# A change to a kernel

A Trainium2 kernel in Tile for eight cores. Each change is traced through the code before it is run; then its result is given, and at the end why.

## The inputs

From the reference program:

~~~python
kernel_name = 'mk_conv_preact_d1_conv_nchw256_r2_e9e849'
_drawn_inputs = setup_float32
def setup_float32(seed: int=0):
    np.random.seed(seed)
    _w = jnp.asarray
    def _rec_inputs():
        import jax
        import jax.numpy as jnp
        _gk = jax.random.key(0)
        x = -8.268e-05 + 0.9999 * jax.random.normal(jax.random.fold_in(_gk, 1), (4, 128, 112, 112), jnp.float32)
        return x
    x = _rec_inputs()
    def _L0_conv_setup():
        import jax, jax.numpy as jnp
        import numpy as np
        WS = 7
        HEADS = 8
        SHIFT = WS // 2
        key = jax.random.key(0)
        k1, k2, k3 = jax.random.split(key, 3)
        B, C, H, W = (4, 128, 112, 112)
        x = jax.random.normal(k1, (B, C, H, W), dtype=jnp.float32)
        w_qkv = jax.random.normal(k2, (3 * C, C), dtype=jnp.float32) * (1.0 / np.sqrt(C))
        b_qkv = jax.random.normal(k3, (3 * C,), dtype=jnp.float32) * 0.02
        return {'x': x, 'w_qkv': w_qkv, 'b_qkv': b_qkv}
    _L0_conv_all = _L0_conv_setup()
    _L0_conv_in = {k: v for k, v in _L0_conv_all.items() if k in ('w_qkv', 'b_qkv')}
    del _L0_conv_all
    return {'x': x, 'L0_conv_w_qkv': _L0_conv_in['w_qkv'], 'L0_conv_b_qkv': _L0_conv_in['b_qkv']}
def setup_float32(seed=0):
    import zlib
    import numpy as np
    out = dict(_drawn_inputs(seed))
    spreads = {}
    factors = {}
    for name, (base, spread) in spreads.items():
        noise = np.random.default_rng([zlib.crc32(name.encode()), seed]).standard_normal(out[name].shape)
        drawn = base * np.exp(spread * noise) if base else spread * noise
        out[name] = jnp.asarray(drawn.astype(out[name].dtype))
    for name, factor in factors.items():
        out[name] = (out[name] * factor).astype(out[name].dtype)
    return out
def setup_inputs():
    return {k: jnp.asarray(v).astype(jnp.bfloat16) for k, v in setup_float32(0).items()}
~~~

## The kernel

This version passes the check below.

~~~python
from concourse import mybir, bass
from concourse.libnrt import ArmIdentity, logical_to_physical_core_id
from concourse.kernels.custom_comms.operand import get_peer_info
from concourse.masks import make_identity
BF = mybir.dt.bfloat16
F32 = mybir.dt.float32
ALU = mybir.AluOpType
ACTF = mybir.ActivationFunctionType
AX = mybir.AxisListType
ET = mybir.EngineType
B, C, H, W = 4, 128, 112, 112
NSTEP = 8
BLK = 784
N_ARMS = 256
def input_shard_spec():
    return {}
def _peer_pa(arm, r):
    lg = arm.logical - arm.logical % 8 + r
    phys = logical_to_physical_core_id(lg, arm.node_id_4, trn_type="TRN2")
    return ArmIdentity(arm.node_id_4 * 128 + phys, n=N_ARMS).pa
def _mask(src, dst):
    return get_peer_info(src, dst).peer_dma_mask
def exact(tc, nc, x, b, out, cst, wk, psP, psS, ident, mask8, wps_i, bqs, nmx):
    bvc = cst.tile([128, 1], BF, name="fbv")
    nc.sync.dma_start(out=bvc[:], in_=b[256:384].rearrange("(p o) -> p o", o=1))
    for i in range(B):
        wi = wps_i[i]
        bp = psP.tile([128, 392], F32, name="fbp", tag="p")
        nc.tensor.matmul(bp[:, 0:1], wi[:, 2, :], nmx[:, i, 0, 17:18], start=True, stop=False)
        nc.tensor.matmul(bp[:, 0:1], wi[:, 2, :], nmx[:, i, 1, 17:18], start=False, stop=True)
        vb = cst.tile([128, 1], F32, name=f"fvb{i}")
        nc.vector.tensor_tensor(out=vb[:], in0=bp[:, 0:1], in1=bvc[:], op=ALU.add)
        with tc.For_i(0, 16) as wr:
            ra = nc.sync.snap(wr * 7 + 3)
            rb = nc.sync.snap((wr * 7 + 7) % 112)
            xt = wk.tile([128, BLK + 8], BF, name="fx", bufs=1)
            yt = wk.tile([128, BLK + 8], BF, name="fy", bufs=1)
            nc.sync.dma_start(out=xt[:, 0:448], in_=x[i, :, bass.ds(ra, 4), :].rearrange("c h w -> c (h w)"))
            nc.sync.dma_start(out=xt[:, 448:784], in_=x[i, :, bass.ds(rb, 3), :].rearrange("c h w -> c (h w)"))
            nc.vector.tensor_copy(out=xt[:, 784:787], in_=xt[:, 0:3])
            for j in range(16):
                xv = xt[:, 3:787].rearrange("c (r j k) -> c j r k", r=7, k=7)[:, j]
                yv = yt[:, 3:787].rearrange("c (r j k) -> c j r k", r=7, k=7)[:, j]
                xw = wk.tile([128, 49], BF, name="fxw", bufs=1)
                nc.vector.tensor_copy(out=xw[:].rearrange("c (r k) -> c r k", k=7), in_=xv)
                qp = psP.tile([128, 392], F32, name="fqp", tag="p")
                nc.tensor.matmul(qp[:, 0:49], wi[:, 0, :], xw[:], start=True, stop=True)
                nc.tensor.matmul(qp[:, 49:98], wi[:, 1, :], xw[:], start=True, stop=True)
                nc.tensor.matmul(qp[0:49, 128:256], xw[:], wi[:, 2, :], start=True, stop=True)
                qs = wk.tile([128, 49], BF, name="fqs", bufs=1)
                nc.vector.tensor_scalar(out=qs[:], in0=qp[:, 0:49], scalar1=bqs[i], scalar2=None, op0=ALU.add)
                ks = wk.tile([128, 8, 49], BF, name="fks", bufs=1)
                nc.vector.tensor_tensor(out=ks[:], in0=qp[:, 49:98].unsqueeze(1).to_broadcast([128, 8, 49]), in1=mask8[:].unsqueeze(2).to_broadcast([128, 8, 49]), op=ALU.mult)
                vs = wk.tile([49, 128], BF, name="fvs", bufs=1)
                nc.vector.tensor_copy(out=vs[:], in_=qp[0:49, 128:256])
                S = psS.tile([128, 2, 512], F32, name="S")
                nc.tensor.matmul(S[0:49, 0, 0:392], qs[:], ks[:].rearrange("c h q -> c (h q)"), start=True, stop=True)
                sv = S[0:49, 0, 0:392].rearrange("q (h k) -> q h k", k=49)
                mx = wk.tile([49, 8], F32, name="fmx", bufs=1)
                nc.vector.tensor_reduce(out=mx[:], in_=sv, axis=AX.X, op=ALU.max)
                e = wk.tile([49, 8, 49], F32, name="fe", bufs=1)
                nc.vector.tensor_tensor(out=e[:], in0=sv, in1=mx[:].unsqueeze(2).to_broadcast([49, 8, 49]), op=ALU.subtract)
                nc.scalar.activation(out=e[:], in_=e[:], func=ACTF.Exp, scale=0.25)
                sm = wk.tile([49, 8], F32, name="fsm", bufs=1)
                nc.vector.tensor_reduce(out=sm[:], in_=e[:], axis=AX.X, op=ALU.add)
                nc.vector.reciprocal(out=sm[:], in_=sm[:])
                pn = wk.tile([49, 8, 49], BF, name="fpn", bufs=1)
                nc.vector.tensor_tensor(out=pn[:], in0=e[:], in1=sm[:].unsqueeze(2).to_broadcast([49, 8, 49]), op=ALU.mult)
                tp = psP.tile([128, 8, 50], BF, name="ftp", tag="p")
                for h in range(8):
                    nc.tensor.transpose(tp[0:49, h, 0:49], pn[:, h, :], ident[0:49, 0:49])
                pt = wk.tile([49, 8, 49], BF, name="fpt", bufs=1)
                nc.vector.tensor_copy(out=pt[:], in_=tp[0:49, :, 0:49])
                op = psP.tile([128, 128], F32, name="fop", tag="p")
                for h in range(8):
                    nc.tensor.matmul(op[0:49, h * 16:h * 16 + 16], pt[:, h, :], vs[:, h * 16:h * 16 + 16], start=True, stop=True)
                on = wk.tile([49, 128], BF, name="fon", bufs=1)
                nc.vector.tensor_copy(out=on[:], in_=op[0:49, :])
                yp = psP.tile([128, 50], BF, name="fyp", tag="p")
                nc.tensor.transpose(yp[:, 0:49], on[:], ident[0:49, 0:49])
                nc.vector.scalar_tensor_tensor(out=yv, in0=yp[:, 0:49].rearrange("c (r k) -> c r k", k=7), scalar=vb[:], in1=xv, op0=ALU.add, op1=ALU.add)
            nc.vector.tensor_copy(out=yt[:, 0:3], in_=yt[:, 784:787])
            nc.sync.dma_start(out=out[i, :, bass.ds(ra, 4), :].rearrange("c h w -> c (h w)"), in_=yt[:, 0:448])
            nc.sync.dma_start(out=out[i, :, bass.ds(rb, 3), :].rearrange("c h w -> c (h w)"), in_=yt[:, 448:784])
def kernel(tc, ins, outs):
    nc = tc.nc
    x, w, b = ins["x"], ins["L0_conv_w_qkv"], ins["L0_conv_b_qkv"]
    out = outs[0]
    from contextlib import ExitStack
    with ExitStack() as es, ExitStack() as es2:
        cst = es.enter_context(tc.sbuf_pool(name="cst", bufs=1))
        wk = es.enter_context(tc.sbuf_pool(name="wk", bufs=3))
        psS = es.enter_context(tc.psum_pool(name="psS", bufs=2))
        psO = es.enter_context(tc.psum_pool(name="psO", bufs=1))
        psP = es.enter_context(tc.psum_pool(name="psP", bufs=2))
        pid = nc.sync.partition_id()
        row0 = nc.sync.snap(pid * 14)
        roww = nc.sync.snap((pid * 14 + 14) % 112)
        xs = [[cst.tile([128, BLK + 8], BF, name=f"x{i}{j}") for j in range(2)] for i in range(B)]
        for i in range(B):
            nc.sync.dma_start(out=xs[i][0][:, 0:784], in_=x[i, :, bass.ds(row0 + 3, 7), :].rearrange("c h w -> c (h w)"))
            nc.sync.dma_start(out=xs[i][1][:, 0:448], in_=x[i, :, bass.ds(row0 + 10, 4), :].rearrange("c h w -> c (h w)"))
            nc.sync.dma_start(out=xs[i][1][:, 448:784], in_=x[i, :, bass.ds(roww, 3), :].rearrange("c h w -> c (h w)"))
        imgs = [[cst.tile([128, BLK], BF, name=f"img{s}_{q}")[:] for q in range(7)] for s in range(NSTEP - 1)]
        img7 = cst.tile([128, 7, BLK + 6], BF, name="img7")
        imgs.append([img7[:, q] for q in range(7)])
        recv = [cst.tile([16 if k == 0 else 48, 128], F32, name=f"recv{k}") for k in range(2)]
        es2.enter_context(tc.manual_schedule(engines={ET.PE, ET.Activation, ET.DVE, ET.Pool}))
        wraw = cst.tile([128, 3, 128], BF, name="wraw")
        nc.scalar.dma_start(out=wraw[:], in_=w[:, :].rearrange("(a o) c -> o a c", a=3))
        bqb = cst.tile([128, 1], BF, name="bqb")
        nc.scalar.dma_start(out=bqb[:], in_=b[0:128].rearrange("(p o) -> p o", o=1))
        bvt = cst.tile([1, 128], BF, name="bvt")
        nc.scalar.dma_start(out=bvt[:], in_=b[256:384].rearrange("(o p) -> o p", o=1))
        nc.scalar.preload_act_table(ACTF.Exp)
        ident = cst.tile([128, 128], BF, name="ident")
        make_identity(nc, ident[:])
        nmx = cst.tile([128, B, 2, 32], BF, name="nmx")
        e17 = cst.tile([1, 32], BF, name="e17")
        vblf = [cst.tile([113, 1088], BF, name=f"vblk{k}") for k in range(3)]
        vblk = [t[:].rearrange("p (a b c) -> p a b c", a=8, b=4) for t in vblf]
        ksb = [cst.tile([128, 8, 2, 64], BF, name=f"ks{k}") for k in range(3)]
        onb = [[cst.tile([128, 4, 8, 16], BF, name=f"on{i}{k}") for k in range(2)] for i in range(B)]
        ys = [cst.tile([128, BLK + 8], BF, name=f"y{s}") for s in range(NSTEP)]
        rd = cst.tile([113, 16, 4, 8], F32, name="rd")
        xws = [[cst.tile([128, 16, 64], BF, name=f"xw{i}{j}") for j in range(2)] for i in range(B)]
        mhalf = cst.tile([128, 4], F32, name="mhalf")
        nc.gpsimd.memset(mhalf[:], -0.5)
        nc.gpsimd.memset(nmx[:], 0.0)
        for k in range(3):
            nc.gpsimd.memset(ksb[k][:, :, :, 49:64], 0.0)
            nc.gpsimd.memset(vblf[k][:].bitcast(F32), 0.0)
        nc.gpsimd.memset(e17[:], 0.0)
        nc.gpsimd.memset(e17[:, 17:19], 1.0)
        Ob = [psO.tile([128, 512], F32, name=f"O{u}") for u in range(2)]
        for u in range(2):
            nc.vector.memset(Ob[u][:], 1.0)
        nc.gpsimd.memset(img7[:, :, BLK:], 1.0)
        nc.gpsimd.memset(ys[NSTEP - 1][:, BLK:], 1.0)
        mm = cst.tile([113, 2, 2], F32, name="mm")
        nc.vector.memset(mm[:, 1], 1.0)
        okm = cst.tile([113, 2], F32, name="okm")
        flg = cst.tile([1, 1], mybir.dt.int32, name="flg")
        onec = cst.tile([128, 1], BF, name="onec")
        nc.gpsimd.memset(onec[:], 1.0)
        g32 = cst.tile([128, 32], F32, name="g32")
        nc.vector.tensor_reduce(out=g32[:], in_=ident[:].rearrange("p (g j) -> p g j", j=4), axis=AX.X, op=ALU.add)
        gm = cst.tile([128, 32, 4], F32, name="gm")
        nc.vector.tensor_scalar(out=gm[:], in0=g32[:].unsqueeze(2).to_broadcast([128, 32, 4]), scalar1=1.0 / 32.0, scalar2=None, op0=ALU.mult)
        sel = []
        for n in (1, 3):
            if n == 1:
                sl = cst.tile([16, 1, 1, 3], F32, name="sel1")
                nc.vector.tensor_reduce(out=sl[:, 0, 0, 0:2], in_=ident[0:16, 0:16].rearrange("p (r s) -> p s r", s=2), axis=AX.X, op=ALU.add)
                nc.vector.tensor_scalar(out=sl[:, 0, 0, 2:3], in0=sl[:, 0, 0, 0:1], scalar1=-1.0, scalar2=None, op0=ALU.mult)
                sl = sl[:].rearrange("p a b c -> p (a b c)")
            else:
                sl = cst.tile([48, 3, 3], F32, name="sel3b")
                nc.vector.tensor_reduce(out=sl[:, :, 0:2], in_=ident[0:48, 0:48].rearrange("p (r i s) -> p i s r", i=3, s=2), axis=AX.X, op=ALU.add)
                nc.vector.tensor_scalar(out=sl[:, :, 2], in0=sl[:, :, 0], scalar1=-1.0, scalar2=None, op0=ALU.mult)
                sl = sl[:].rearrange("p a b -> p (a b)")
            sel.append(sl)
        mev = cst.tile([128, 1], F32, name="mev")
        mod = cst.tile([128, 1], F32, name="mod")
        idv = ident[:].rearrange("p (h e d) -> p h e d", e=2, d=16)
        nc.vector.tensor_reduce(out=mev[:], in_=idv[:, :, 0, :], axis=AX.XY, op=ALU.add)
        nc.vector.tensor_reduce(out=mod[:], in_=idv[:, :, 1, :], axis=AX.XY, op=ALU.add)
        mask8 = cst.tile([128, 8], F32, name="mask8")
        nc.vector.tensor_reduce(out=mask8[:], in_=ident[:].rearrange("p (h d) -> p h d", d=16), axis=AX.X, op=ALU.add)
        rows2 = cst.tile([128, 1], F32, name="rows2")
        nc.vector.tensor_reduce(out=rows2[:], in_=ident[:, 113:115], axis=AX.X, op=ALU.add)
        nrow = cst.tile([128, 1], F32, name="nrow")
        nc.vector.tensor_scalar(out=nrow[:], in0=ident[:, 114:115], scalar1=-1.0, scalar2=None, op0=ALU.mult)
        identx = cst.tile([128, 98], BF, name="identx")
        nc.vector.tensor_scalar(out=identx[:].rearrange("p (a q) -> p a q", a=2), in0=ident[:].rearrange("p (a q) -> p a q", a=2)[:, :, 0:49], scalar1=rows2[:], scalar2=None, op0=ALU.add)
        for i in range(B):
            for j in range(2):
                if i < 2:
                    nc.vector.memset(xws[i][j][:, :, 49:64], 0.0)
                else:
                    nc.scalar.mul(xws[i][j][:, :, 49:64], ident[:, 0:1].unsqueeze(2).to_broadcast([128, 16, 15]), 0.0)
        def mkxw(i, j, hf, eng):
            xt, xw = xs[i][j], xws[i][j]
            cp = nc.scalar.copy if eng == "A" else nc.gpsimd.tensor_copy
            if hf == 0:
                cp(out=xt[:, 784:787], in_=xt[:, 0:3])
            v = slice(hf * 8, hf * 8 + 8)
            cp(
                out=xw[:, v, 0:49].rearrange("c j (r k) -> c j r k", k=7),
                in_=xt[:, 3:787].rearrange("c (r j k) -> c j r k", r=7, k=7)[:, v],
            )
        cc = es2.enter_context(tc.collective(
            replica_groups=[list(range(8))],
            shared_outs=[t for im in imgs[:-1] for t in im] + [img7[:]] + [t[:] for t in recv],
            sems=2 * NSTEP + 2,
        ))
        ssem, rsem = cc.sems[:2 * NSTEP], cc.sems[2 * NSTEP:]
        mine = [cst.tile([2 if k == 0 else 6, 128], F32, name=f"mine{k}") for k in range(2)]
        def bstats(i, j, st):
            for q in range(2):
                nc.vector.bn_stats(out=st[:, j * 2 + q, :], in_=xs[i][j][:, q * 392:q * 392 + 392])
        def baggr(st, mv):
            nc.vector.bn_aggr(out=mv, in_=st)
            nc.vector.scalar_tensor_tensor(out=mv[:, 1:2], in0=mv[:, 0:1], scalar=mv[:, 0:1], in1=mv[:, 1:2], op0=ALU.mult, op1=ALU.add)
        def gmat(mv, dst, n):
            gps = Ob[0][:, 272:400]
            nc.tensor.matmul(gps[0:2 * n, :], mv, gm[:].rearrange("p g j -> p (g j)"), start=True, stop=True)
            nc.scalar.copy(out=dst, in_=gps[0:2 * n, :])
        sts = [cst.tile([128, 4, 6], F32, name=f"st{i}") for i in range(B)]
        mva = cst.tile([128, B, 2], F32, name="mva")
        mvs = [mva[:, i, :] for i in range(B)]
        def bcast(k):
            cc.remote_dma_broadcast_einops(recv[k][:], mine[k][:], remote_sem=rsem[k], repeat="R p f -> S (R p) f")
            cc.wait_inc(rsem[k], 16, acquire=[recv[k][:]])
        wps = psP.tile([128, 3, 128], BF, name="wps", tag="p")
        for a in range(3):
            nc.tensor.transpose(wps[:, a, :], wraw[:, a, :], ident[:])
        wT = cst.tile([128, 3, 128], BF, name="wT")
        nc.scalar.copy(out=wT[:], in_=wps[:])
        sacc = cst.tile([128, 8], F32, name="sacc")
        junk = cst.tile([128, 784], BF, name="junk")
        def astat(i, j, c, sq):
            if sq:
                nc.scalar.activation(out=junk[:], in_=xs[i][j][:, 0:784], func=ACTF.Square, scale=float(1568.0 ** -0.5), accum_out=sacc[:, c:c + 1])
            else:
                nc.scalar.activation(out=junk[:], in_=xs[i][j][:, 0:784], func=ACTF.Copy, scale=1.0 / 1568.0, accum_out=sacc[:, c:c + 1])
        bstats(0, 0, sts[0])
        bstats(0, 1, sts[0])
        baggr(sts[0][:], mvs[0])
        mkxw(0, 0, 0, "P")
        mkxw(0, 0, 1, "P")
        mkxw(0, 1, 0, "P")
        mkxw(0, 1, 1, "P")
        astat(1, 0, 0, False)
        astat(1, 0, 2, True)
        gmat(mvs[0], mine[0][:], 1)
        bcast(0)
        astat(1, 1, 1, False)
        astat(1, 1, 3, True)
        astat(3, 0, 4, False)
        astat(3, 0, 5, True)
        for k in range(3):
            vh = vblk[k].rearrange("p w g (e f) -> p (w g) e f", f=17)
            nc.vector.memset(vh[0:49, :, 0, 16:17], 1.0)
            nc.vector.memset(vh[64:113, :, 1, 16:17], 1.0)
        bstats(2, 0, sts[2])
        bstats(2, 1, sts[2])
        mkxw(1, 0, 0, "P")
        mkxw(1, 0, 1, "P")
        wps_i = {}
        bqs = {}
        bvf = {}
        rss = {}
        def fold_a(i0, n, rk):
            aps = Ob[1][:, 468:484]
            nc.tensor.matmul(aps[:, 0:3 * n], rk[:], sel[0 if n == 1 else 1], start=True, stop=True)
            av = aps[:, 0:3 * n].rearrange("p (n t) -> p n t", t=3)
            ms = cst.tile([128, n, 3], F32, name=f"ms{i0}")
            ve = cst.tile([128, n], F32, name=f"ve{i0}")
            nc.vector.tensor_copy(out=ms[:], in_=av)
            nmb = ms[:, :, 2:3].to_broadcast([128, n, 2])
            hi = nmx[:, i0:i0 + n, 0, 17:19]
            yield
            nc.vector.tensor_tensor(out=ve[:], in0=ms[:, :, 0], in1=ms[:, :, 2], op=ALU.mult)
            nc.vector.tensor_copy(out=hi, in_=nmb)
            yield
            nc.vector.tensor_tensor(out=ve[:], in0=ve[:], in1=ms[:, :, 1], op=ALU.add)
            nc.vector.tensor_tensor(out=nmx[:, i0:i0 + n, 1, 17:19], in0=nmb, in1=hi, op=ALU.subtract)
            yield
            nc.vector.tensor_scalar(out=ve[:], in0=ve[:], scalar1=0.0, scalar2=1e-5, op0=ALU.max, op1=ALU.add)
            rs = cst.tile([128, n], F32, name=f"rs{i0}")
            nc.gpsimd.tensor_tensor(out=rs[:], in0=ve[:], in1=mhalf[:, 0:n], op=ALU.pow)
            for q in range(n):
                rss[i0 + q] = rs[:, q:q + 1]
            yield
        def fold_w(i):
            wi = cst.tile([128, 3, 128], BF, name=f"wp{i}")
            nc.vector.tensor_scalar(out=wi[:], in0=wT[:], scalar1=rss[i], scalar2=None, op0=ALU.mult)
            wps_i[i] = wi
        fb = {}
        def pe_bias(i0, n):
            bps = Ob[0][:, 468:472]
            for q in range(n):
                wi = wps_i[i0 + q]
                nc.tensor.matmul(bps[:, q:q + 1], wi[:, 0, :], nmx[:, i0 + q, 0, 17:18], start=True, stop=False)
                nc.tensor.matmul(bps[:, q:q + 1], wi[:, 0, :], nmx[:, i0 + q, 1, 17:18], start=False, stop=True)
            bqi = cst.tile([128, n], F32, name=f"bq{i0}")
            nc.vector.tensor_tensor(out=bqi[:], in0=bps[:, 0:n], in1=bqb[:].to_broadcast([128, n]), op=ALU.add)
            for q in range(n):
                bqs[i0 + q] = bqi[:, q:q + 1]
        def pe_vbias(i, S):
            wi = wps_i[i]
            for v in range(2):
                bp, cs = S[96:128, v, 392:456], slice(64 * v, 64 * v + 64)
                nc.tensor.matmul(bp, nmx[:, i, 0, :], wi[:, 2, cs], start=True, stop=False)
                nc.tensor.matmul(bp, nmx[:, i, 1, :], wi[:, 2, cs], start=False, stop=False)
                nc.tensor.matmul(bp, e17[:], bvt[:, cs], start=False, stop=True)
            fb[i] = S
        def ev_vbias(i):
            bp = fb[i][96:128, :, 392:456]
            bft = cst.tile([128, 128], BF, name=f"bvf{i}")
            bf = bft[96:128, :].rearrange("p (v c) -> p v c", v=2)
            nc.vector.tensor_copy(out=bf, in_=bp)
            nc.vector.scalar_tensor_tensor(out=bf, in0=bf, scalar=nrow[96:128, :], in1=bp, op0=ALU.mult, op1=ALU.add)
            for k in range(2):
                nc.gpsimd.tensor_copy(out=onb[i][k][96:128].rearrange("p a h d -> p a (h d)"), in_=bft[96:128, :].unsqueeze(1).to_broadcast([32, 4, 128]))
        qss, kss, Ss, Es, pq = {}, {}, {}, {}, {}
        def xh_(h):
            s, hf = divmod(h, 2)
            i, j = divmod(s, 2)
            return i, xws[i][j][:, hf * 8:hf * 8 + 8]
        def pe_q(h):
            i, xh = xh_(h)
            qp = psP.tile([128, 392], F32, name="qp", tag="p")
            nc.tensor.matmul(qp[:], wps_i[i][:, 0, :], xh[:, :, 0:49], start=True, stop=True)
            pq[h, "q"] = qp
        def ev_q(h):
            i, xh = xh_(h)
            qs = wk.tile([128, 8, 49], BF, name="qs")
            nc.scalar.activation(out=qs[:].rearrange("c j q -> c (j q)"), in_=pq[h, "q"][:], func=ACTF.Identity, bias=bqs[i])
            qss[h] = qs
        def pe_k(h):
            i, xh = xh_(h)
            kp = psP.tile([128, 392], F32, name="kp", tag="p")
            nc.tensor.matmul(kp[:], wps_i[i][:, 1, :], xh[:, :, 0:49], start=True, stop=True)
            pq[h, "k"] = kp
        def ev_k(h):
            kc = wk.tile([128, 392], BF, name="kc")
            nc.scalar.copy(out=kc[:], in_=pq[h, "k"][:])
            kv = kc[:].rearrange("c (j q) -> c j q", q=49)
            pq[h, "kv"] = kv
        def ev_km(h):
            ks, kv = ksb[h % 3], pq[h, "kv"]
            eng = nc.vector if h < KMV else nc.gpsimd
            eng.tensor_scalar(out=ks[:, :, 0, 0:49], in0=kv, scalar1=mev[:], scalar2=None, op0=ALU.mult)
            eng.tensor_scalar(out=ks[:, :, 1, 0:49], in0=kv, scalar1=mod[:], scalar2=None, op0=ALU.mult)
        def pe_v(h):
            i, xh = xh_(h)
            vp = psP.tile([128, 4, 128], F32, name="vp", tag="p")
            for k in range(4):
                nc.tensor.matmul(vp[:, k, :], xh[:, 2 * k:2 * k + 2].rearrange("c e q -> c (e q)"), wps_i[i][:, 2, :], start=True, stop=True)
            pq[h, "v"] = vp
        def ev_v(h, n):
            vh = vblk[h % 3].rearrange("p (k t) g (e f) -> p k t g e f", t=2, f=17)
            vpv = pq[h, "v"][:].rearrange("p w (g e d) -> p w g e d", e=2, d=16)
            e, t = divmod(n, 2)
            nc.vector.tensor_copy(out=vh[64 * e:64 * e + 49, :, t, :, e, 0:16], in_=vpv[64 * t:64 * t + 49, :, :, e, :])
        def pe_S(h, u, vb=None):
            S = psS.tile([128, 2, 512], F32, name="S")
            if vb is not None:
                pe_vbias(vb, S)
            for v in range(NF(h, u)):
                nc.tensor.matmul(S[:, v, 0:392], ident[:], xh_(h)[1][:, :, 0:49], start=True, stop=True)
            ks, qs = ksb[h % 3][:].rearrange("c k e q -> c k (e q)"), qss[h]
            for k in range(8):
                for v in range(2):
                    g = u * 2 + v
                    nc.tensor.matmul(S[:, v, k * 49:k * 49 + 49], ks[32 * g:32 * g + 32, k, :], qs[32 * g:32 * g + 32, k, :], start=True, stop=True)
            Ss[h, u] = S
        def ev_S(h, u):
            if u == 0:
                Es[h] = wk.tile([113, 4, 8, 49], BF, name="E")
            nc.scalar.activation(out=Es[h][:, 2 * u:2 * u + 2].rearrange("p g j q -> p g (j q)"), in_=Ss[h, u][0:113, :, 0:392], func=ACTF.Exp, scale=0.25)
        def pe_O(h, u):
            E, vb = Es[h], vblk[h % 3]
            for k in range(4 * u, 4 * u + 4):
                for g in range(4):
                    o0 = (k // 2 - 2 * u) * 136 + g * 34
                    p0 = 64 * (k % 2)
                    nc.tensor.matmul(Ob[u][p0:p0 + 49, o0:o0 + 34], E[:, g, k, :], vb[:, k, g, :], start=True, stop=True)
        def ev_rec(h, u):
            ov = Ob[u][0:113, 0:272].rearrange("p (a h f) -> p a h f", h=8, f=17)
            nc.vector.reciprocal(out=rd[:, h, 2 * u:2 * u + 2], in_=ov[:, :, :, 16])
        def ev_mul(h, u):
            ov = Ob[u][0:113, 0:272].rearrange("p (a h f) -> p a h f", h=8, f=17)
            r = rd[:, h, 2 * u:2 * u + 2]
            nc.vector.tensor_tensor(out=onb[h // 4][h % 2][0:113, 2 * u:2 * u + 2], in0=ov[:, :, :, 0:16], in1=r.unsqueeze(3).to_broadcast([113, 2, 8, 16]), op=ALU.mult)
        def pe_T(h, u):
            i, xh = xh_(h)
            nc.tensor.matmul(Ob[u][:, 272:468], ident[:], xh[:, 4 * u:4 * u + 4, 0:49], start=True, stop=False, skip_group_check=True)
            for a in range(2):
                nc.tensor.matmul(Ob[u][:, 272 + a * 98:370 + a * 98], onb[h // 4][h % 2][0:115, 2 * u + a].rearrange("p h d -> p (h d)"), identx[0:115, :], start=False, stop=(a == 1), skip_group_check=True)
        def ev_T(h, u):
            s, hf = divmod(h, 2)
            yr = ys[s][:, 3:787].rearrange("c (r q) -> c r q", r=7)[:, :, hf * 56:hf * 56 + 56].rearrange("c r (j k) -> c j r k", k=7)[:, 4 * u:4 * u + 4]
            tv = Ob[u][:, 272:468].rearrange("c (w r k) -> c w r k", r=7, k=7)
            nc.scalar.copy(out=yr, in_=tv)
            if hf == 1 and u == 1:
                nc.scalar.copy(out=ys[s][:, 0:3], in_=ys[s][:, 784:787])
        def bits(m):
            return bin(m).count("1")
        def send(arm, s):
            r = arm.logical % 8
            if r:
                tgt = _peer_pa(arm, 0)
                nb = [bits(_mask(_peer_pa(arm, q), tgt)) for q in range(1, 8)]
                c = 1 if nb[r - 1] < max(nb) else 0
                n = BLK + 6 if s == NSTEP - 1 else BLK
                cc.remote_dma(imgs[s][r - 1], ys[s][:, 0:n], remote_sem=ssem[2 * s + c], pid=tgt.pnc, routing_id=tgt.rid, dma_engine_mask=_mask(arm.pa, tgt))
        NH = 2 * NSTEP
        def NF(h, u):
            return 1 if u == 0 else 0
        KMV = 6
        def ok(h):
            return 0 <= h < NH
        for _ in fold_a(0, 1, recv[0]):
            pass
        mkxw(1, 1, 0, "P")
        mkxw(1, 1, 1, "P")
        nc.vector.bn_stats(out=sts[3][:, 0, :], in_=xs[3][1][:, 0:392])
        fold_w(0)
        pe_bias(0, 1)
        nc.vector.bn_stats(out=sts[3][:, 1, :], in_=xs[3][1][:, 392:784])
        fa = None
        def step_fa():
            if fa is not None:
                next(fa, None)
        def guard(q, k, h0, h1):
            rv = rd[:, h0:h1].rearrange("p h a b -> p (h a b)")
            nc.vector.tensor_reduce(out=mm[:, q, k:k + 1], in_=rv, axis=AX.X, op=ALU.min if q else ALU.max)
        def guard(q, k, h0, h1):
            rv = rd[:, h0:h1].rearrange("p h a b -> p (h a b)")
            nc.vector.tensor_reduce(out=mm[:, q, k:k + 1], in_=rv, axis=AX.X, op=ALU.min if q else ALU.max)
        pe_k(0)
        ev_k(0)
        pe_q(0)
        ev_q(0)
        ev_km(0)
        pe_k(1)
        ev_k(1)
        baggr(sts[2][:], mvs[2])
        baggr(sts[3][:, 0:2, :], mvs[3])
        nc.vector.tensor_tensor(out=mvs[1], in0=sacc[:, 0:4:2], in1=sacc[:, 1:4:2], op=ALU.add)
        nc.vector.scalar_tensor_tensor(out=mvs[3], in0=mvs[3], scalar=0.5, in1=sacc[:, 4:6], op0=ALU.mult, op1=ALU.add)
        ev_km(1)
        pe_q(1)
        pe_S(0, 0)
        pe_S(0, 1)
        ev_S(0, 0)
        ev_q(1)
        gmat(mva[:, 1:4, :].rearrange("p i t -> p (i t)"), mine[1][:], 3)
        bcast(1)
        ev_S(0, 1)
        pe_v(0)
        for n in range(4):
            ev_v(0, n)
        pe_k(2)
        ev_k(2)
        pe_S(1, 0)
        ev_S(1, 0)
        ev_km(2)
        pe_S(1, 1, 0)
        ev_vbias(0)
        pe_q(2)
        ev_q(2)
        pe_v(1)
        pe_k(3)
        ev_S(1, 1)
        ev_k(3)
        for it in range(0, NH):
            if it >= 2 and it % 2 == 0:
                for arm in tc.SwitchCoreId([ET.Pool], n=N_ARMS):
                    send(arm, it // 2 - 1)
            pe_O(it, 0)
            pe_O(it, 1)
            if it == 0:
                fa = fold_a(1, 3, recv[1])
                step_fa()
            if ok(it + 1):
                for n in range(4):
                    ev_v(it + 1, n)
                    step_fa()
            if it == NH - 2:
                guard(0, 0, 0, NH - 2)
            for u in range(2):
                ev_rec(it, u)
                ev_mul(it, u)
            if it == NH - 1:
                guard(0, 1, NH - 2, NH)
                guard(1, 1, 0, NH)
                nc.vector.tensor_scalar(out=okm[:], in0=mm[:, 0], scalar1=1e25, scalar2=None, op0=ALU.is_le)
                nc.vector.scalar_tensor_tensor(out=ys[NSTEP - 1][0:113, BLK + 4:BLK + 6], in0=mm[:, 1], scalar=1e-25, in1=okm[:], op0=ALU.is_ge, op1=ALU.mult)
            if ok(it + 3):
                ev_km(it + 3)
            if it in (0, 2, 3):
                fold_w(max(it, 1))
            if it == 0:
                for i in (2, 3):
                    for j in range(2):
                        for hf in range(2):
                            mkxw(i, j, hf, "P")
            if ok(it + 3):
                pe_q(it + 3)
                ev_q(it + 3)
            if ok(it + 2):
                pe_S(it + 2, 0)
                ev_S(it + 2, 0)
                vb_i = {1: 1, 4: 2, 5: 3}.get(it)
                pe_S(it + 2, 1, vb_i)
                if vb_i:
                    ev_vbias(vb_i)
            if ok(it + 4) and it != 0:
                pe_k(it + 4)
                ev_k(it + 4)
            if ok(it + 2):
                pe_v(it + 2)
            for u in range(2):
                pe_T(it, u)
                ev_T(it, u)
            if it == 0:
                pe_bias(1, 1)
                pe_k(4)
                ev_k(4)
            if it == 3:
                pe_bias(2, 2)
            if ok(it + 2):
                ev_S(it + 2, 1)
        def store(s, r, src):
            i, j = divmod(s, 2)
            r0 = 14 * r + 7 * j + 3
            n0 = min(7, H - r0)
            nc.sync.dma_start(out=out[i, :, r0:r0 + n0, :].rearrange("c h w -> c (h w)"), in_=src[:, 0:n0 * 112])
            if n0 < 7:
                nc.sync.dma_start(out=out[i, :, 0:7 - n0, :].rearrange("c h w -> c (h w)"), in_=src[:, n0 * 112:784])
        for arm in tc.SwitchCoreId([ET.Pool, ET.SP], n=N_ARMS):
            send(arm, NSTEP - 1)
            if arm.logical % 8 == 0:
                cc.wait_entry_barrier(synchronizes=[])
                nb = [bits(_mask(_peer_pa(arm, q), arm.pa)) for q in range(1, 8)]
                far = [q for q in range(1, 8) if nb[q - 1] < max(nb)]
                near = [q for q in range(1, 8) if q not in far]
                for s in range(NSTEP):
                    for c, grp in enumerate((near, far)):
                        if grp:
                            cc.wait_inc(ssem[2 * s + c], sum(nb[q - 1] for q in grp), acquire=[imgs[s][q - 1] for q in grp])
                for s in range(NSTEP):
                    store(s, 0, ys[s])
                    for q in near + far:
                        store(s, q, imgs[s][q - 1])
        fps = psP.tile([128, 16], F32, name="fps", tag="p")
        nc.tensor.matmul(fps[0:1, 0:14], onec[:], img7[:, :, BLK + 4:BLK + 6], start=True, stop=True)
        nc.tensor.matmul(fps[0:1, 14:16], onec[:], ys[NSTEP - 1][:, BLK + 4:BLK + 6], start=True, stop=True)
        fmn = cst.tile([1, 1], F32, name="fmn")
        nc.vector.tensor_reduce(out=fmn[:], in_=fps[0:1, 0:16], axis=AX.X, op=ALU.min)
        nc.vector.tensor_scalar(out=flg[:], in0=fmn[:], scalar1=127.5, scalar2=None, op0=ALU.is_lt)
        es2.close()
        _, (fv,) = nc.values_load_multi_w_load_instructions(flg[:], engines=[ET.PE, ET.Activation, ET.DVE, ET.SP, ET.Pool], min_val=0, max_val=1, skip_runtime_bounds_check_because="the flag is the 0 or 1 of a compare")
        with tc.If(fv != 0):
            exact(tc, nc, x, b, out, cst, wk, psP, psS, ident, mask8, wps_i, bqs, nmx)
~~~

## The check

Each version is built for the chip and then run in the instruction-level simulator with its race detector on. The run must end, and the outputs must be finite and agree with the reference within bounds. A version can fail by a data race, a semaphore race, a deadlock, NaN or inf, wrong values, a read of memory that it has not written, or a refusal by the build. The simulator fills memory that was never written with NaN and refuses most reads of bytes that still belong to an earlier tile. Tile gives a tile its slot at its first write; tiles of one tag take their slots in the order in which the code first writes them, while other ready work may be reordered; a deadlock over slots is found when the kernel is built. The race detector takes semaphore waits and drains, with what follows from them, as order. Queue order serves between TensorE's matmuls and transposes, except in the row-tile case below; on another engine it does not order a compute instruction's write after an earlier compute instruction's read, whatever the distance. It also counts as data races, when nothing orders them, two engines on one PSUM bank and 32-partition quadrant, reads included; two matmuls from different row tiles of one tiling mode into one bank and quadrant; and two Pool instructions in which different Q7 cores both read or both write the same 16 partitions, the cores being counted from each operand's start partition. A wait on an engine's compute instruction covers its earlier compute instructions. Most reads of SBUF or PSUM bytes last written under another tensor's name are refused, padding included.

## Change 1, to the kernel above

~~~diff
--- before.py
+++ after.py
@@ -217,6 +217,10 @@
             nc.tensor.transpose(wps[:, a, :], wraw[:, a, :], ident[:])
         wT = cst.tile([128, 3, 128], BF, name="wT")
         nc.scalar.copy(out=wT[:], in_=wps[:])
+        def fill(n, c=384):
+            S = psS.tile([128, 2, 512], F32, name="S")
+            for _ in range(n):
+                nc.tensor.matmul(S[:, 0, 0:c], ident[:], wT[:].rearrange("c a o -> c (a o)")[:, 0:c], start=True, stop=True)
         sacc = cst.tile([128, 8], F32, name="sacc")
         junk = cst.tile([128, 784], BF, name="junk")
         def astat(i, j, c, sq):
@@ -233,7 +237,9 @@
         mkxw(0, 1, 1, "P")
         astat(1, 0, 0, False)
         astat(1, 0, 2, True)
+        fill(6)
         gmat(mvs[0], mine[0][:], 1)
+        fill(3)
         bcast(0)
         astat(1, 1, 1, False)
         astat(1, 1, 3, True)
@@ -384,9 +390,10 @@
             s, hf = divmod(h, 2)
             yr = ys[s][:, 3:787].rearrange("c (r q) -> c r q", r=7)[:, :, hf * 56:hf * 56 + 56].rearrange("c r (j k) -> c j r k", k=7)[:, 4 * u:4 * u + 4]
             tv = Ob[u][:, 272:468].rearrange("c (w r k) -> c w r k", r=7, k=7)
-            nc.scalar.copy(out=yr, in_=tv)
+            cp = nc.vector.tensor_copy if u == 1 and h < NH - 2 else nc.scalar.copy
+            cp(out=yr, in_=tv)
             if hf == 1 and u == 1:
-                nc.scalar.copy(out=ys[s][:, 0:3], in_=ys[s][:, 784:787])
+                cp(out=ys[s][:, 0:3], in_=ys[s][:, 784:787])
         def bits(m):
             return bin(m).count("1")
         def send(arm, s):
@@ -408,6 +415,7 @@
         mkxw(1, 1, 0, "P")
         mkxw(1, 1, 1, "P")
         nc.vector.bn_stats(out=sts[3][:, 0, :], in_=xs[3][1][:, 0:392])
+        fill(6)
         fold_w(0)
         pe_bias(0, 1)
         nc.vector.bn_stats(out=sts[3][:, 1, :], in_=xs[3][1][:, 392:784])
@@ -415,9 +423,6 @@
         def step_fa():
             if fa is not None:
                 next(fa, None)
-        def guard(q, k, h0, h1):
-            rv = rd[:, h0:h1].rearrange("p h a b -> p (h a b)")
-            nc.vector.tensor_reduce(out=mm[:, q, k:k + 1], in_=rv, axis=AX.X, op=ALU.min if q else ALU.max)
         def guard(q, k, h0, h1):
             rv = rd[:, h0:h1].rearrange("p h a b -> p (h a b)")
             nc.vector.tensor_reduce(out=mm[:, q, k:k + 1], in_=rv, axis=AX.X, op=ALU.min if q else ALU.max)
@@ -435,7 +440,8 @@
         ev_km(1)
         pe_q(1)
         pe_S(0, 0)
-        pe_S(0, 1)
+        pe_S(0, 1, 0)
+        ev_vbias(0)
         ev_S(0, 0)
         ev_q(1)
         gmat(mva[:, 1:4, :].rearrange("p i t -> p (i t)"), mine[1][:], 3)
@@ -449,30 +455,34 @@
         pe_S(1, 0)
         ev_S(1, 0)
         ev_km(2)
-        pe_S(1, 1, 0)
-        ev_vbias(0)
+        pe_O(0, 0)
+        pe_O(0, 1)
+        for u in range(2):
+            ev_rec(0, u)
+            ev_mul(0, u)
+        pe_S(1, 1)
         pe_q(2)
         ev_q(2)
         pe_v(1)
+        ev_S(1, 1)
+        fa = fold_a(1, 3, recv[1])
+        step_fa()
         pe_k(3)
-        ev_S(1, 1)
         ev_k(3)
         for it in range(0, NH):
+            if it:
+                pe_O(it, 0)
+                pe_O(it, 1)
+            if ok(it + 1):
+                for n in range(1 if it else 0, 4):
+                    ev_v(it + 1, n)
+                    step_fa()
             if it >= 2 and it % 2 == 0:
                 for arm in tc.SwitchCoreId([ET.Pool], n=N_ARMS):
                     send(arm, it // 2 - 1)
-            pe_O(it, 0)
-            pe_O(it, 1)
-            if it == 0:
-                fa = fold_a(1, 3, recv[1])
-                step_fa()
-            if ok(it + 1):
-                for n in range(4):
-                    ev_v(it + 1, n)
-                    step_fa()
             if it == NH - 2:
                 guard(0, 0, 0, NH - 2)
-            for u in range(2):
+            for u in range(2 if it else 0):
                 ev_rec(it, u)
                 ev_mul(it, u)
             if it == NH - 1:
@@ -506,6 +516,8 @@
                 pe_v(it + 2)
             for u in range(2):
                 pe_T(it, u)
+                if u and ok(it + 2):
+                    ev_v(it + 2, 0)
                 ev_T(it, u)
             if it == 0:
                 pe_bias(1, 1)
~~~

### Trace

1. Hunks in order.
 - `fill(n, c=384)` is new. It allocates a psS tile of tag `S` (two banks) and issues n matmuls from `ident` and `wT` into `S[:, 0, 0:384]`.
 - `fill(6)` and `fill(3)` go around the first `gmat`.
 - `ev_T` uses `nc.vector.tensor_copy` for u==1 and h<14, the wrap copy `ys[s][:, 0:3]` included.
 - `fill(6)` goes before `fold_w(0)`.
 - One of two identical `guard` definitions goes.
 - `pe_vbias(0)`/`ev_vbias(0)` move from S(1,1) to S(0,1), before `bcast(1)`.
 - `pe_O(0,*)`, `ev_rec(0,*)` and `ev_mul(0,*)` move to the prologue, as does the first `fold_a(1, 3, recv[1])` step.
 - The loop skips those for it=0, starts `ev_v` at n=1 for it>0, and puts the Pool `send` after `ev_v`.
 - `ev_v(it + 2, 0)` goes between `pe_T(it,1)` and `ev_T(it,1)`.

2. Fill operands. `wT` is [128,3,128] BF, so the flattened view has 384 columns, all written by `nc.scalar.copy(out=wT[:], in_=wps[:])` before the first fill. The output is 384 fp32 = 1536 bytes, inside one 2 KiB bank, and the stationary operand is 128x128. The banks are psS 2x2, psO 2 and psP 2, eight in all; tag `S` keeps its shape, so no bank is added.

3. Do unread fill tiles block the `S` slots? Order: fill A slot 0, fill B slot 1, fill C slot 0, S(0,0) slot 1, S(0,1) slot 0, S(1,0) slot 1, S(1,1) slot 0. A fill tile's only accessors are its matmuls, earlier on the PE. S(1,0) needs `ev_S(0, 0)`, written earlier. S(1,1) needs `ev_S(0, 1)` and `ev_vbias(0)`, both earlier. S(2,0) and S(2,1) need `ev_S(1,0)` and `ev_S(1,1)`, both in the prologue. No slot waits on a later instruction.

4. Can stale fill bytes be read? `ev_S` reads `[0:113, :, 0:392]`. The loop over k=0..7, v=0..1 writes 8*49=392 columns on 128 partitions in both banks, under the new tile. `ev_vbias(0)` reads `[96:128, :, 392:456]`, which `pe_vbias` writes for both v in that same tile. Every such byte has a writer of the right name.

5. Bias move. `pe_vbias(0)` needs `wps_i[0]` from `fold_w(0)`, `nmx[:, 0]` from `fold_a(0, 1, recv[0])`, `e17` and `bvt`: all earlier. Each v runs start, middle, stop before any other matmul of its bank, and NF(0,1)=0, so no `first_mm` lands inside the group. In the bank, `e17[:]` has K=1, M=32 and the score matmuls have K=32, M=128 at rows 64 and 96. These are different tile shapes, so not two row tiles of one tiling mode.

6. The rows of `onb`: Pool copies the bias to `onb[0][k][96:128]`, and `ev_mul(0,u)` then writes 0:113, overlapping 96:113. Is the bias still first? Yes: `ev_vbias(0)` stands before `ev_S(0, 0)`, `ev_mul(0, u)` after `ev_km(2)`, and the overlap gives a dependency from Pool to DVE. Rows 113 and 114 keep the bias for `pe_T`'s `0:115`. The copies now precede the Pool wait of `bcast(1)`. Their input needs PE and DVE work that does not depend on recv[1], so no cycle across cores arises. Both copies read and write from partition 96, so the same Q7 cores serve both.

7. Early `pe_O(0)`. `Es[0]` has both halves from `ev_S(0,0)` and `ev_S(0,1)`, and `vblk[0]` has four `ev_v(0, n)`. `Ob[0]` was last used by the second `gmat` at columns 272:400, read by ScalarE into `mine[1]`. `pe_O(0,0)` writes 0:272 of that bank, and a bank-level dependency on one tensor orders it after that read. Rows 49:64 hold the 1.0 of the memset, so `ev_rec` reads finite data.

8. `fold_a` count. The prologue step reaches yield 1 (matmul into `Ob[1][:, 468:477]`, copy to `ms`). At it=0, n=0 reaches yield 2, n=1 yield 3, n=2 yield 4 with `rss[1..3]` set, and n=3 exhausts it with default None. `fold_w(1)` follows in it=0. `recv[1]` needs `mine[1]`, made by earlier instructions on every core, so PE and DVE blocking here cannot hold back any core's broadcast. The matmul into `Ob[1]` comes after `ev_mul(0,1)` read that bank, and the tensor dependency orders them.

9. Split `ev_v`. it=0 does `ev_v(1, 0..3)`, then `ev_v(2, 0)` after `pe_T(0,1)`. it=1 does `ev_v(2, 1..3)`, then `ev_v(3, 0)`. it=13 ends with `ev_v(15, 0)` and it=14 completes n=1..3. it=15 adds none. Nothing is skipped. `ev_v(it+2, 0)` writes `vblk[(it+2)%3]`, last read by `pe_O(it-1)`, an iteration earlier.

10. Does the split hold a psP slot too long? The prologue ends vp1 slot 0, kp3 slot 1. At it=0: qp3 takes whichever slot is free, vp1's after `ev_v(1,*)` or kp3's after `ev_k(3)`, both earlier; then vp2 and kp4. At it=1: qp4 needs one free slot, and `ev_k(4)` and `ev_v(2, 3)`, the last readers of kp4 and vp2, both precede it; then kp5 and vp3. At it=2: qp5 and kp6 come after `ev_v(3, 3)`, the last reader of vp3. Every release precedes its reuse in text.

11. `ev_T` on VectorE. Output view and `tv` are both [128,4,7,7], PSUM fp32 to SBUF bf16 with one PSUM input: legal. For hf=1, u=1, j=15, r=6 gives columns 784:787, so the wrap copy reads DVE's own result. The Trainium skill's Vector engine page says the DRAIN after every DVE op does not make a same-engine read-after-write safe; Tile tracks this RAW on `ys[s]` and supplies the wait. ScalarE writes windows 0..3 and VectorE 4..7 of a half, disjoint bytes. The reads are in different banks, `Ob[0]` and `Ob[1]`. `pe_O(it+1,1)` must wait for VectorE instead of ScalarE, by the same tensor dependency.

12. Sends. At it=2, `send(arm, 0)` reads `ys[0]`, finished by `ev_T(1,*)` in it=1, now from two engines, both tracked. At it=14 it reads `ys[6]` (h=12,13). `ys[7]` (h=14,15) stays wholly on ScalarE apart from the flag columns. Moving the Pool switch below `ev_v` takes away no producer.

13. Guards. One `guard` definition remains. `rd[:, 0]` is written by the prologue `ev_rec(0,*)`, so the maximum over 0..13 at it=14 and the minimum over 0..15 at it=15 read written values.

14. Weighing: no place fails. The riskiest new access is `ev_mul(0, u)` over `onb` rows 96:113 after the moved Pool copies, closed by `ev_vbias(0)` standing right after `pe_S(0, 1, 0)`. Next is the held vp slot, closed by `ev_v(it + 1, n)` preceding `pe_q(it + 3)`. The forecast is a pass, with a small remainder for tracking that the printed lines do not show.

Verdict before the run: it passes the check (chance of passing: 88 in 100).

### Result

The version passed the check.

## Why change 1 passed

A near version read memory that it had not written, or went out of bounds:

~~~text
concourse.bass_interp.WorkerFailure: Worker process crashed during simulation: 2 (exit code 1), 3 (exit code 1), 4 (exit code 1), 5 (exit code 1), 6 (exit code 1), 7 (exit code 1), 8 (exit code 1)
Worker 2 raised RuntimeError: Attempt to read data for sbuf tensor y0_213 (id: 86) accessed memory that's partially uninitialized
(The other workers' errors are in this exception's `raised`, and on stderr.)
~~~

From that version to this one:

~~~diff
--- before.py
+++ after.py
@@ -441,5 +441,6 @@
         pe_q(1)
         pe_S(0, 0)
-        pe_S(0, 1)
+        pe_S(0, 1, 0)
+        ev_vbias(0)
         ev_S(0, 0)
         ev_q(1)
@@ -460,6 +461,5 @@
             ev_rec(0, u)
             ev_mul(0, u)
-        pe_S(1, 1, 0)
-        ev_vbias(0)
+        pe_S(1, 1)
         pe_q(2)
         ev_q(2)
@@ -471,16 +471,14 @@
         ev_k(3)
         for it in range(0, NH):
-            if it >= 2 and it % 2 == 0:
-                for arm in tc.SwitchCoreId([ET.Pool], n=N_ARMS):
-                    send(arm, it // 2 - 1)
             if it:
                 pe_O(it, 0)
                 pe_O(it, 1)
             if ok(it + 1):
-                for n in range(4):
+                for n in range(1 if it else 0, 4):
                     ev_v(it + 1, n)
-                    if n == 0 and it > 0:
-                        ev_T(it - 1, 1)
                     step_fa()
+            if it >= 2 and it % 2 == 0:
+                for arm in tc.SwitchCoreId([ET.Pool], n=N_ARMS):
+                    send(arm, it // 2 - 1)
             if it == NH - 2:
                 guard(0, 0, 0, NH - 2)
@@ -519,6 +517,7 @@
             for u in range(2):
                 pe_T(it, u)
-                if u == 0 or it >= NH - 2:
-                    ev_T(it, u)
+                if u and ok(it + 2):
+                    ev_v(it + 2, 0)
+                ev_T(it, u)
             if it == 0:
                 pe_bias(1, 1)
~~~

The place where the change could most easily have broken is the order of `send` against `ev_T`. At it=2, `send(arm, it // 2 - 1)` ships `ys[0][:, 0:784]` from every core with nonzero rank. Its last producer is `ev_T(1, 1)`: windows 12 to 15 of each row, and then the wrap copy into `ys[s][:, 0:3]`. In this version `ev_T(it, u)` runs for both u inside its own iteration, so `ev_T(1, 1)` is traced in it=1, before that send. At it=14 the same holds for `ys[6]`, finished by h=13.

The near version put `send` at the head of the iteration and held `ev_T(it - 1, 1)` back until after `ev_v(it + 1, 0)`. The code therefore reads `ys[0]` before `ev_T(1, 1)` writes it. Tile orders a read after the writes traced before it; a write traced later becomes a write after the read and supplies no data. The message fits: `y0_213` is "partially uninitialized". Workers 2 to 8 crashed and worker 1 is not listed, which likely reflects `if r:`, since rank 0 sends nothing.

The deciding rule, no read before a write, comes from the check and the message; the order comes from the code.

On a chip. No chip run of this version is shown, and a pass in the simulator leaves that open.

The trace in hindsight. Step 12 decided it: `ys[0]` is finished "by `ev_T(1,*)` in it=1", before the send at it=2.

Step 5 is false in "In the bank … at rows 64 and 96": with u=1, g = 2 + v, so bank v=0 takes only row 64 and bank v=1 only row 96.

Step 6 is false in "the Pool wait of `bcast(1)`": `cc.wait_inc` by default executes nothing and holds no engine; readers of `recv[1]` wait.

Step 11 is loose in "gives columns 784:787": 3 + 6*112 + 15*7 = 780, so the window is 780:787, which contains them.

None of these alters the conclusion. The pass settles, for the simulator, the unread fill tiles of step 3 and the vp slots of step 10.

To carry over. When a software-pipelined loop moves a send or a producer across an iteration boundary, list every writer of the sent buffer, the last half-tile and wrap copy included, and check that each is traced before the send in the first trip that sends.
